# A change to a kernel

A Trainium2 kernel in raw Bass. Each change is traced through the code before it is run; then its result is given, and at the end why.

## The inputs

From the reference program:

~~~python
kernel_name = 'mk_sandwich_d1_jaxref_r4_7f2b18'
~~~

The reference program's inputs, by name, type and shape:

~~~text
L0_attn_x: float32 [16, 1024, 256]
L0_attn_w_qkv: float32 [256, 768]
L0_attn_w_proj: float32 [256, 256]
L0_ffn_W_base: float32 [256, 256]
L0_ffn_b_base: float32 [256]
L0_ffn_Wd1: float32 [8, 256, 64]
L0_ffn_bd1: float32 [8, 64]
L0_ffn_Wd2: float32 [8, 64, 256]
L0_ffn_bd2: float32 [8, 256]
L0_ffn_Wa_down: float32 [8, 256, 64]
L0_ffn_ba_down: float32 [8, 64]
L0_ffn_Wa_up: float32 [8, 64, 256]
L0_ffn_ba_up: float32 [8, 256]
~~~

## The kernel

This version passes the check below. Parts that the changes do not touch are left out, as marked.

~~~python
from contextlib import ExitStack
import concourse.bass as bass
from concourse import mybir
F32 = mybir.dt.float32
F16 = mybir.dt.float16
U32 = mybir.dt.uint32
ALU = mybir.AluOpType
ACT = mybir.ActivationFunctionType
AX = mybir.AxisListType
class Signal:
    def __init__(self, sem, per_batch, unit=1):
        self.sem, self.per_batch, self.unit = sem, per_batch, unit
    def at(self, batch, events):
        return (batch * self.per_batch + events) * self.unit
def first(batch):
    return isinstance(batch, int) and batch == 0
def sandwich_kernel(nc, x, w_qkv, w_proj, W_base, b_base, Wd1, bd1, Wd2, bd2, Wa_down, ba_down, Wa_up, ba_up, out):
    B, N, C = x.shape
    P = 128
    T = N // P
    KC = C // P
    HEADS, M = 16, 64
    D = C // HEADS
    PAIRS = HEADS // 2
    GROUP = N // M
# ... lines 26 to 28 left out
    HALF = N // 2
# ... lines 30 to 38 left out
    with ctx:
        def sb(name, shape, dt=F32):
            return ctx.enter_context(nc.sbuf_tensor(name, shape, dt))
        def sig(name, per_batch, unit=1):
            return Signal(ctx.enter_context(nc.semaphore(name)), per_batch, unit)
        identf = sb("identf", [P, P])
        ident = sb("ident", [P, P], F16)
        onesf = sb("onesf", [P, HD2])
        sel32 = sb("sel32", [P, HD2])
        ones16 = sb("ones16", [P, P], F16)
        pool16 = sb("pool16", [P, P // GROUP], F16)
# ... lines 50 to 62 left out
        wqkv = sb("wqkv", [P, 2, KC, 3 * C], F16)
        wd1 = sb("wd1", [P, 2, KC, EH], F16)
        bd1_2 = sb("bd1_2", [2, EH], F16)
        wbase = sb("wbase", [P, 2, KC, C], F16)
        wdown = sb("wdown", [P, NE, 2, KC, HID], F16)
        bdownT = sb("bdownT", [HID, NE])
        wup = sb("wup", [HID + 1, NE, C])
        wproj = sb("wproj", [P, KC, C])
        R2 = sb("R2", [P, EP, GR])
        m2b2T = sb("m2b2T", [P, KC, NE])
        b2sq = sb("b2sq", [1, NE])
        xin = sb("xin", [P, T, C])
        xin16 = xin[:, :, :].bitcast(F16)
        xtmp = sb("xtmp", [P, T // 2, C])
        xres = sb("xres", [P, T, C])
        yout = sb("yout", [P, T, C])
        stats = sb("stats", [P, 4, T, 6])
        mv = sb("mv", [P, 4, T, 2])
# ... lines 81 to 87 stand in the diff
        QS = sb("QS", [P, PAIRS, N], F16)
        KS = sb("KS", [P, PAIRS, N], F16)
        ao = QS[:, :, :].rearrange("p a n -> p (a n)").bitcast(F32)[:, 0:T * C].rearrange("p (t c) -> p t c", t=T)
        KlB = sb("KlB", [P, PAIRS, P], F16)
        QlB = sb("QlB", [P, PAIRS, P], F16)
        KlC = sb("KlC", [P, PAIRS, M], F16)
        LB = sb("LB", [P, 2, 2, 2, P], F16)
        LC = sb("LC", [P, 2, 2, M], F16)
        V = sb("V", [P, T, PAIRS, HD2])
        E = sb("E", [P, ESLOTS, HALF])
        mx3 = sb("mx3", [P, PAIRS, 2])
        nm3 = sb("nm3", [P, 2, PAIRS])
        F3 = sb("F3", [P, PAIRS, 2], F16)
        F3T = sb("F3T", [2 * PAIRS, P], F16)
        mx1 = sb("mx1", [P, T, HEADS])
        nm1 = sb("nm1", [P, T, PAIRS, 2])
        F1 = sb("F1", [P, T, PAIRS, 4], F16)
# ... lines 105 to 121 left out
        x16 = sb("x16", [P, 2, T, C + 2], F16)
        x2T = sb("x2T", [P, 2, KC, N], F16)
        H = sb("H", [P, 2, T, EH], F16)
# ... lines 125 to 132 left out
        dsel = sb("dsel", [P, 2, KC, HID], F16)
        usel = sb("usel", [HID + 1, C])
        bsel = sb("bsel", [HID, 1])
        hid = sb("hid", [HID + 1, N])
        ringA = [ctx.enter_context(nc.psum_tensor(f"ringA{i}", [P, 512], F32)) for i in range(3)]
        ringF = [ctx.enter_context(nc.psum_tensor(f"ringF{i}", [P, 512], F32)) for i in range(2)]
        NS = [ctx.enter_context(nc.psum_tensor(f"NS{i}", [P, 512], F32)) for i in range(2)]
        KV = ctx.enter_context(nc.psum_tensor("KV", [P, 512], F32))
        USES_A = ([("pk", k) for k in range(4)] + [("kl", 0), ("ql", 0)] + [("pv", k) for k in range(4)]
                  + [("lk", k) for k in range(3)] + [("lq", k) for k in range(2)] + [("pk", k) for k in (4, 5)]
                  + [("m3", k) for k in range(4)] + [("pk", 6), ("m3", 4), ("pk", 7)]
                  + [("m3", k) for k in range(5, 16)] + [("f3", 0)])
        for k in range(16):
# ... lines 146 to 154 stand in the diff
        USES_F += [("pad", 0)] * (len(USES_F) % 2)
        USES_A += [("pad", 0)] * (-len(USES_A) % 3)
        kinds = {}
        for kind, k in USES_A + USES_F + [("sv", 3), ("ss", 3)]:
            kinds[kind] = max(kinds.get(kind, 0), k + 1)
        full = {kind: sig("full_" + kind, n) for kind, n in kinds.items()}
        freed = {kind: sig("freed_" + kind, n) for kind, n in kinds.items()}
        def bank(kind, k):
            if (kind, k) in USES_A:
                return ringA[USES_A.index((kind, k)) % 3]
            if kind == "sv":
                return (NS[0], NS[1], NS[0], KV)[k]
            if kind == "ss" and k != 1:
                return (KV, None, KV, NS[1])[k]
            return ringF[USES_F.index((kind, k)) % 2]
        def last_reader(b, kind, k):
            uses, n = (USES_A, 3) if (kind, k) in USES_A else (USES_F, 2)
            at = uses.index((kind, k))
            if kind in AHEAD:
# ... lines 174 to 177 left out
            while uses[at - n][0] == "pad" or last and uses[at - n][0] in AHEAD:
                at -= n
            kind, k = uses[at - n]
            return freed[kind], b + 1 if kind in AHEAD else b, k + 1
        s_load = sig("weights_loaded", 1, 16)
        s_const = sig("constants_copied", 1, 16)
        s_set = sig("setup_step", 1)
        s_setp = sig("setup_step_pool", 1)
        s_fold = sig("fold_rows_made", 1)
        s_amax = sig("magnitudes", 1)
        s_setpe = sig("setup_step_pe", 1)
        s_apart = ctx.enter_context(nc.semaphore("apart"))
        x_in = sig("x_loaded", 1, 16)
        x_res = sig("x_residual_loaded", 1, 16)
        y_out = sig("y_stored", 1, 16)
        st_done = [sig(f"stats{i}", 2 * T) for i in range(4)]
        rs_done = [sig(f"rstd{i}", 4) for i in range(4)]
# ... lines 195 to 200 stand in the diff
        l_hi = sig("landmark_hi", 2)
        s2_full = sig("s2_full", 1)
        k2 = sig("k2", 5)
        k2e = sig("k2e", 1)
        k2b = sig("k2b", 2)
        k2t_full = sig("k2t_full", 2)
        k2t_blk = sig("k2t_blk", 2)
        ct_full = sig("ct_full", 1)
        cb_full = sig("cb_full", 1)
        dm = sig("dm", 4)
        a0_full = sig("a0_full", 1)
        a0_done = sig("a0_done", 1)
        m3_step = sig("m3_step", 4)
# ... lines 214 to 254 left out
        assert o <= ESLOTS * HALF
# ... lines 256 to 258 left out
        b1hi = small[0:2, EH:2 * EH].bitcast(F16)[:, 0:EH]
# ... lines 260 to 278 left out
        def _(sp):
            load = lambda dst, src: sp.dma_start(dst, src).then_inc(s_load.sem, 16)
            sp.dma_start(xin[:, :, :], x[0, :, :].rearrange("(t p) c -> p t c", p=P)).then_inc(x_in.sem, 16)
            load(f_qkv, chan(w_qkv))
            load(f_base, chan(W_base))
            for k in range(KC):
                load(f_d1[:, k, :].rearrange("p (e h) -> p e h", e=NE), Wd1[:, k * P:(k + 1) * P, :].rearrange("e p h -> p e h"))
                load(f_dn[:, k, :].rearrange("p (e h) -> p e h", e=NE), Wa_down[:, k * P:(k + 1) * P, :].rearrange("e p h -> p e h"))
            load(wproj[:, :, :], chan(w_proj))
            for r in range(2):
                load(f_b1[r:r + 1, :], bd1.rearrange("(a e) h -> a (e h)", a=1))
            load(f_w2, Wd2.rearrange("(q e) h c -> (e h) q c", e=2))
            load(f_b2, bd2)
            load(f_bd, ba_down)
# ... lines 293 to 298 stand in the diff
            sp.dma_start(KS[96:96 + 2 * PAIRS, :, :], KS[0:2 * PAIRS, :, :]).then_inc(s_const.sem, 16)
            sp.wait_ge(s_set.sem, DVE_SETUP)
            tok = lambda t: t.rearrange("(t p) c -> p t c", p=P)
            def residual(b):
                if not first(b):
                    sp.wait_ge(y_done.sem, y_done.at(b - 1, 2))
                    sp.sem_inc(s_apart, 1)
                sp.dma_start(xres[:, :, :], tok(x[b, :, :])).then_inc(x_res.sem, 16)
            def store(b):
# ... lines 308 to 316 stand in the diff
                    if j == 2:
                        if not first(b):
                            sp.wait_ge(x1_done.sem, x1_done.at(b - 1, 2))
                            sp.sem_inc(s_apart, 1)
                    sp.wait_ge(freed["pk"].sem, freed["pk"].at(b, 2 * j + 2))
                    sp.sem_inc(s_apart, 1)
                    S = KS if j < 2 else QS
                    for q in range(4):
                        for a, part in enumerate((0, 1, 0)):
                            sp.dma_start(S[32 * a:32 * a + 32, 4 * (j % 2) + q, :],
                                         stage[32 * q:32 * q + 32, j % 2, part, :]).then_inc(stk[j].sem, 16)
                sp.wait_ge(freed["f3"].sem, freed["f3"].at(b, 1))
                sp.sem_inc(s_apart, 1)
                sp.dma_start(QlB[96:96 + 2 * PAIRS, :, :], F3T[:, :].unsqueeze(1).to_broadcast([2 * PAIRS, PAIRS, P]))\
                    .then_inc(fold3.sem, 16)
# ... lines 332 to 337 stand in the diff
            body(0, True)
            body(1, True)
            with sp.Fori(2, B - 1) as b:
                body(b, True)
            body(B - 1, False)
            store(B - 1)
            sp.wait_ge(y_out.sem, y_out.at(B - 1, 1))
        @block.gpsimd
        def _(pool):
            made = [0]
            def step(ins):
                made[0] += 1
                ins.then_inc(s_setp.sem, 1)
# ... lines 351 to 353 left out
            step(pool.memset(pool16[:, :], 1.0 / GROUP))
            step(affine(pool, pool16[:, :], ALU.is_ge, 0.0, 0, [[-GROUP, P // GROUP]], 1))
            step(affine(pool, pool16[:, :], ALU.is_ge, 0.0, GROUP - 1, [[GROUP, P // GROUP]], -1))
# ... lines 357 to 369 left out
            def inverse_std(b, i, eps):
                pool.wait_ge(st_done[i].sem, st_done[i].at(b, 2 * T))
                pool.sem_inc(s_apart, 1)
                pool.tensor_scalar(vtmp[:, i, :], mv[:, i, :, 1], eps[:, 0:1], None, ALU.add).then_inc(rs_done[i].sem, 1)
                pool.wait_ge(rs_done[i].sem, rs_done[i].at(b, 1))
                pool.sem_inc(s_apart, 1)
                pool.tensor_tensor(rstd[:, i, :], vtmp[:, i, :], neg_half[:, :].to_broadcast([P, T]), ALU.pow).then_inc(rs_done[i].sem, 1)
                pool.wait_ge(rs_done[i].sem, rs_done[i].at(b, 2))
                pool.sem_inc(s_apart, 1)
                pool.tensor_tensor(vtmp[:, i, :], mv[:, i, :, 0], rstd[:, i, :], ALU.mult).then_inc(rs_done[i].sem, 1)
                pool.wait_ge(rs_done[i].sem, rs_done[i].at(b, 3))
                pool.sem_inc(s_apart, 1)
                pool.tensor_scalar(nmr[:, i, :], vtmp[:, i, :], -1.0, None, ALU.mult).then_inc(rs_done[i].sem, 1)
                pool.wait_ge(rs_done[i].sem, rs_done[i].at(b, 4))
                pool.sem_inc(s_apart, 1)
# ... lines 385 to 387 left out
            def norm1(b):
                inverse_std(b, 0, eps_ln)
                for g in range(2):
                    if g:
                        pool.wait_ge(xhi.sem, xhi.at(b, 1))
                        pool.sem_inc(s_apart, 1)
                        pool.wait_ge(xlo.sem, xlo.at(b, 1))
                        pool.sem_inc(s_apart, 1)
                    else:
                        if not first(b):
                            pool.wait_ge(xhi.sem, xhi.at(b - 1, 2))
                            pool.sem_inc(s_apart, 1)
# ... lines 400 to 402 left out
                    pool.wait_ge(xhi.sem, xhi.at(b, g + 1))
                    pool.sem_inc(s_apart, 1)
                    pool.tensor_tensor(xin16[:, g * G:(g + 1) * G, C:2 * C], xtmp[:, :, :],
                                       xin16[:, g * G:(g + 1) * G, 0:C], ALU.subtract).then_inc(xlo.sem, 1)
            def kernel2_blocks(b):
                if not first(b):
                    pool.wait_ge(x2lo.sem, x2lo.at(b - 1, 2))
                    pool.sem_inc(s_apart, 1)
                pool.wait_ge(k2.sem, k2.at(b, 5))
                pool.sem_inc(s_apart, 1)
# ... lines 413 to 415 left out
                pool.sem_inc(s_apart, 1)
# ... lines 417 to 419 left out
                pool.sem_inc(s_apart, 1)
# ... lines 421 to 425 left out
            def norm2(b):
                inverse_std(b, 2, eps_ln)
                if not first(b):
                    pool.wait_ge(y_out.sem, y_out.at(b - 1, 1))
                    pool.sem_inc(s_apart, 1)
                for t in range(T):
                    affine_norm(yout[:, t, :], xres[:, t, :], 2, t).then_inc(xn2.sem, 1)
                for g in range(2):
                    pool.wait_ge(x2hi.sem, x2hi.at(b, g + 1))
                    pool.sem_inc(s_apart, 1)
                    pool.tensor_tensor(x16[:, 1, g * G:(g + 1) * G, 0:C], yout[:, g * G:(g + 1) * G, :],
                                       x16[:, 0, g * G:(g + 1) * G, 0:C], ALU.subtract).then_inc(x2lo.sem, 1)
            def ffn_residual(b):
# ... lines 439 to 441 left out
                for g in range(2):
                    pool.wait_ge(yn.sem, yn.at(b, (g + 1) * G))
                    pool.sem_inc(s_apart, 1)
                    pool.tensor_tensor(yout[:, g * G:(g + 1) * G, :], yout[:, g * G:(g + 1) * G, :],
                                       xres[:, g * G:(g + 1) * G, :], ALU.add).then_inc(y_done.sem, 1)
            def body(b, more):
                if not first(b):
                    norm2(b - 1)
                kernel2_blocks(b)
                if more:
                    norm1(b + 1)
                if not first(b):
# ... lines 454 to 480 left out
            body(B - 1, False)
            norm2(B - 1)
            ffn_residual(B - 1)
        @block.scalar
        def _(act):
            A = nc.scalar.activation
            act.wait_ge(s_setp.sem, POOL_FOLD)
            A(KS[0:2 * PAIRS, :, :], fsel.unsqueeze(2).to_broadcast([2 * PAIRS, PAIRS, N]), ACT.Copy).then_inc(s_fold.sem, 1)
            def take(b, kind, k):
                act.wait_ge(full[kind].sem, full[kind].at(b, k + 1))
                return bank(kind, k)
            def halves1(b, groups):
# ... lines 493 to 506 stand in the diff
                        act.wait_ge(stk[j - 2].sem, stk[j - 2].at(b, 12))
                    for h in range(2):
                        k = 2 * j + h
                        A(stage[:, j % 2, 0, h * HALF:(h + 1) * HALF], take(b, "pk", k)[:, :], ACT.Copy)\
                            .then_inc(pk_hi.sem, 1)
            def landmarks(b):
                for n, kind in enumerate(("kl", "ql")):
                    ps = take(b, kind, 0)[:, 0:2 * M].rearrange("p (g m) -> p g m", g=2)
                    if n == 0:
                        A(LC[:, 0, :, :], ps, ACT.Copy)
                    for h in range(2):
                        ins = A(LB[:, n, 0, :, h * M:(h + 1) * M], ps, ACT.Identity, scale=head_mask[:, h:h + 1])
                    ins.then_inc(l_hi.sem, 1)
            def landmark_stack(b):
                for k in range(2):
                    A(KlB[0:96, :, :].rearrange("p (g q) n -> p q g n", g=2)[:, 2 * k:2 * k + 2, :, :],
                      take(b, "lk", k)[0:96, :].rearrange("p (q g n) -> p q g n", q=2, g=2), ACT.Copy).then_inc(freed["lk"].sem, 1)
                A(KlC[0:96, :, :].rearrange("p (g q) m -> p q g m", g=2),
                  take(b, "lk", 2)[0:96, :].rearrange("p (q g m) -> p q g m", q=4, g=2), ACT.Copy).then_inc(freed["lk"].sem, 1)
                for k in range(2):
                    A(QlB[0:96, :, :].rearrange("p (g q) n -> p q g n", g=2)[:, 2 * k:2 * k + 2, :, :],
                      take(b, "lq", k)[0:96, :].rearrange("p (q g n) -> p q g n", q=2, g=2), ACT.Copy).then_inc(freed["lq"].sem, 1)
            def values(b):
                for k in range(4):
                    A(V[:, 2 * k:2 * k + 2, :, :], take(b, "pv", k)[:, :].rearrange("p (t a d) -> p t a d", t=2, a=PAIRS),
                      ACT.Copy).then_inc(freed["pv"].sem, 1)
            def kernel2_exp(b):
                act.wait_ge(k2.sem, k2.at(b, 2))
                A(K2c[:, :, :], K2c[:, :, :], ACT.Exp, scale=score_scale[:, 0:1]).then_inc(k2e.sem, 1)
            def kernel2_transposed(b):
                for q in range(2):
                    act.wait_ge(k2t_full.sem, k2t_full.at(b, q + 1))
                    A(Bblk[:, 4 * q:4 * q + 4, :], NS[1 - q][:, :].rearrange("p (a n) -> p a n", a=4), ACT.Copy)\
                        .then_inc(k2t_blk.sem, 1)
            def fold_rows3(b):
                A(F3T[:, :], take(b, "f3", 0)[0:2 * PAIRS, :].bitcast(F16)[:, 0:P], ACT.Copy).then_inc(freed["f3"].sem, 1)
            def fold_rows1(b):
                A(F1T, take(b, "f1", 0)[0:4 * PAIRS, :].bitcast(F16), ACT.Copy).then_inc(freed["f1"].sem, 1)
            def exp3(b, k):
                ps = take(b, "s3", k)
                if k >= ESLOTS:
                    act.wait_ge(kv_full.sem, kv_full.at(b, k - ESLOTS + 1))
                A(E[:, k % ESLOTS, :], ps[:, :], ACT.Exp, scale=score_scale[:, 0:1]).then_inc(freed["s3"].sem, 1)
            def exp1(b, k):
                ps = take(b, "s1", k)
                if k == 0:
                    act.wait_ge(kv_full.sem, kv_full.at(b, 2 * T))
                if k >= ESLOTS:
                    act.wait_ge(full["sv"].sem, full["sv"].at(b, (k - ESLOTS) // GP + 1))
                A(E[:, k % ESLOTS, :], ps[:, :], ACT.Exp, scale=score_scale[:, 0:1]).then_inc(freed["s1"].sem, 1)
            def ns_blocks(b, k):
                act.wait_ge((a0_done if k == 0 else ns_x).sem, (a0_done if k == 0 else ns_x).at(b, 1 if k == 0 else 2 * k))
                A(Ablk[0:M, :, 0:M], X[0:M, :, 0:M], ACT.Copy)
                A(Ablk[M:P, :, M:P], X[M:P, :, 0:M], ACT.Copy).then_inc(ns_a.sem, 1)
            def ns_copy(b, k):
                for q in range(2):
                    act.wait_ge(ns_b.sem, ns_b.at(b, 2 * k + q + 1))
                    A(T1[:, 4 * q:4 * q + 4, :], NS[q][:, 0:4 * XA].rearrange("p (a n) -> p a n", a=4), ACT.Copy)\
                        .then_inc(ns_t.sem, 1)
            def attn_out(b, ks):
                for k in ks:
                    A(ao[:, 2 * k:2 * k + 2, :], take(b, "pr", k)[:, :].rearrange("p (t c) -> p t c", t=2), ACT.Copy)\
                        .then_inc(freed["pr"].sem, 1)
            def halves2(b, groups):
                if not first(b):
                    act.wait_ge(full["gr"].sem, full["gr"].at(b - 1, EP))
                for g in groups:
                    act.wait_ge(xn2.sem, xn2.at(b, 4 * g + 4))
                    A(x16[:, 0, 4 * g:4 * g + 4, 0:C], yout[:, 4 * g:4 * g + 4, :], ACT.Copy).then_inc(x2hi.sem, 1)
            def transposed2(b):
                for part, kind in ((0, "x2h"), (1, "x2l")):
                    for k in range(4):
                        A(x2T[:, part, k // 2, (k % 2) * HALF:(k % 2 + 1) * HALF], take(b, kind, k)[:, :], ACT.Copy)\
                            .then_inc(freed[kind].sem, 1)
                A(xsum[:, :], take(b, "xs", 0)[:, 0:KC], ACT.Copy).then_inc(freed["xs"].sem, 1)
            def hidden(b, t):
                A(H[:, 0, t, :], take(b, "h", t)[:, :], ACT.Relu).then_inc(h_hi.sem, 1)
            def adapter(b):
                for k in range(2):
                    if k == 0:
                        act.wait_ge(sel.sem, sel.at(b, 3))
                    A(hid[0:HID, k * HALF:(k + 1) * HALF], take(b, "dn", k)[0:HID, :], ACT.Relu,
                      scale=scale_w[0:HID, 3:4], bias=bsel[:, 0:1]).then_inc(freed["dn"].sem, 1)
            def ffn_out(b, k):
                A(yout[:, 2 * k:2 * k + 2, :], take(b, "ff", k)[:, :].rearrange("p (t c) -> p t c", t=2), ACT.Copy)\
                    .then_inc(freed["ff"].sem, 1)
            def body(b, more):
                ffn = not first(b)
# ... lines 595 to 620 left out
                for k in range(5):
                    ns_copy(b, k)
                    if ffn and k == 4:
                        adapter(b - 1)
                    if 1 <= k < 4:
                        exp1(b, 2 * k - 2)
                        exp1(b, 2 * k - 1)
                    ns_blocks(b, k + 1)
                    if k == 3:
                        exp1(b, 6)
                        exp1(b, 7)
                    if more and k < 2:
                        halves1(b + 1, (k,))
                if ffn:
                    for k in range(4):
# ... lines 636 to 650 stand in the diff
                body(b, True)
            body(B - 1, False)
            halves2(B - 1, (0, 1))
            transposed2(B - 1)
            for t in range(T):
                hidden(B - 1, t)
            adapter(B - 1)
            for k in range(4):
                ffn_out(B - 1, k)
        @block.tensor
        def _(pe):
            MM = nc.tensor.matmul
            TR = nc.tensor.transpose
# ... lines 664 to 673 left out
            for q in range(EP):
                for k in range(KC):
                    MM(ringF[0][:, q * P:(q + 1) * P], f_w2T[:, k, q, :], f_w2T[:, k, q, :], start=k == 0, stop=k == KC - 1)
            for q in range(EP):
                for k in range(KC):
                    MM(ringF[1][:, q * NE:(q + 1) * NE], f_w2T[:, k, q, :], b2T[:, k, :], start=k == 0, stop=k == KC - 1)
            for k in range(KC):
                ins = MM(NS[1][0:1, 0:NE], onesf[:, 0:1], b2s[:, k, :], start=k == 0, stop=k == KC - 1)
            ins.then_inc(s_setpe.sem, 1)
            PASSES = ((0, 0), (1, 0), (0, 1))
            def three(dst, left, right):
                n = 0
                for k in range(KC):
                    for a, c in PASSES:
                        ins = MM(dst, left(a, k), right(c, k), start=n == 0, stop=n == 3 * KC - 1)
                        n += 1
                return ins
            def done(ins, kind):
                ins.then_inc(full[kind].sem, 1)
            def get(b, kind, k):
                reader, batch, events = last_reader(b, kind, k)
# ... lines 695 to 718 stand in the diff
                    ps = get(b, "lk", k)
                    for i in range(2):
                        q = 2 * k + i
                        for a, part in enumerate((0, 0, 1)):
                            ins = MM(ps[32 * a:32 * a + 32, i * 2 * P:(i + 1) * 2 * P], ident[:, 32 * q:32 * q + 32],
                                     LB[:, 0, part, :, :].rearrange("p g n -> p (g n)"), start=True, stop=True)
                    done(ins, "lk")
                ps = get(b, "lk", 2)
                for q in range(4):
                    for a, part in enumerate((0, 1, 0)):
                        ins = MM(ps[32 * a:32 * a + 32, q * P:(q + 1) * P], ident[:, 32 * q:32 * q + 32],
                                 LC[:, part, :, :].rearrange("p g m -> p (g m)"), start=True, stop=True)
                done(ins, "lk")
                pe.wait_ge(freed["ql"].sem, freed["ql"].at(b, 1))
                for k in range(2):
                    ps = get(b, "lq", k)
                    for i in range(2):
                        q = 2 * k + i
                        for a, part in enumerate((0, 0, 1)):
                            ins = MM(ps[32 * a:32 * a + 32, i * 2 * P:(i + 1) * 2 * P], ident[:, 32 * q:32 * q + 32],
                                     LB[:, 1, part, :, :].rearrange("p g n -> p (g n)"), start=True, stop=True)
                    done(ins, "lq")
            def tokens(b, ks):
# ... lines 742 to 753 stand in the diff
                    ps = get(b, kind, 0)
                    for g in range(2):
                        ins = three(ps[:, g * M:(g + 1) * M], lambda a, kc: wqkv[:, a, kc, c0 + g * P:c0 + (g + 1) * P],
                                    lambda a, kc: xlT[:, a, kc, :])
                    done(ins, kind)
                for k in range(4):
# ... lines 760 to 766 stand in the diff
            def kernel2_scores(b):
                pe.wait_ge(freed["lk"].sem, freed["lk"].at(b, 3))
                pe.wait_ge(freed["lq"].sem, freed["lq"].at(b, 2))
                if not first(b):
                    pe.wait_ge(th_done.sem, th_done.at(b - 1, 3))
                for p in range(PAIRS):
                    ins = MM(NS[0][:, p * M:(p + 1) * M], QlB[0:96, p, :], KlC[0:96, p, :], start=True, stop=True)
                ins.then_inc(s2_full.sem, 1)
            def kernel2_transpose(b):
                pe.wait_ge(k2b.sem, k2b.at(b, 1))
                if not first(b):
                    pe.wait_ge(th_done.sem, th_done.at(b - 1, 4))
# ... lines 779 to 785 left out
            def first_iterate(b):
                pe.wait_ge(dm.sem, dm.at(b, 3))
                MM(NS[1][:, 256:256 + PAIRS], Wt[0:PAIRS, 0, :], identf[0:PAIRS, 0:PAIRS],
                   start=True, stop=True).then_inc(cb_full.sem, 1)
                pe.wait_ge(k2b.sem, k2b.at(b, 2))
                for p in range(PAIRS):
                    ins = MM(NS[0][:, p * M:(p + 1) * M], Bblk[:, p, :], K2Tc[:, p, :], start=True, stop=True)
                ins.then_inc(a0_full.sem, 1)
            def maxima3(b, k):
# ... lines 795 to 799 left out
                ps = get(b, "m3", k)
                done(MM(ps[:, :], QlB[0:96, p, :], KS[0:96, p, h * HALF:(h + 1) * HALF], start=True, stop=True), "m3")
            def maxima1(b, k):
# ... lines 803 to 805 left out
                ps = get(b, "m1", k)
                for i in range(4):
                    p = 4 * h + i
                    ins = MM(ps[:, i * P:(i + 1) * P], QS[0:96, p, t * P:(t + 1) * P], KlB[0:96, p, :], start=True, stop=True)
                done(ins, "m1")
            def fold3_transpose(b):
                pe.wait_ge(m3_step.sem, m3_step.at(b, 4))
                done(TR(get(b, "f3", 0)[0:2 * PAIRS, :].bitcast(F16)[:, 0:P], F3[:, :, :].rearrange("p a j -> p (a j)"),
                        ident[:, :]), "f3")
            def fold1_transpose(b):
                pe.wait_ge(m1_step.sem, m1_step.at(b, 3))
                ps = get(b, "f1", 0)[0:4 * PAIRS, :].bitcast(F16)
                for t in range(T):
                    ins = TR(ps[:, t * P:(t + 1) * P], F1[:, t, :, :].rearrange("p a j -> p (a j)"), ident[:, :])
                done(ins, "f1")
            def scores3(b, k):
# ... lines 822 to 824 left out
                ps = get(b, "s3", k)
                rows = 96 + 2 * PAIRS
                for j in range(GP):
                    p = g * GP + j
                    ins = MM(ps[:, j * P:(j + 1) * P], KS[0:rows, p, t * P:(t + 1) * P], QlB[0:rows, p, :], start=True, stop=True)
                done(ins, "s3")
            def sum_values(b, k):
                g, t = k // T, k % T
                pe.wait_ge(freed["s3"].sem, freed["s3"].at(b, k + 1))
                if k == 0:
                    pe.wait_ge(freed["pv"].sem, freed["pv"].at(b, 4))
                    if not first(b):
                        pe.wait_ge(w_done.sem, w_done.at(b - 1, 3))
                for i in range(2):
                    for j in range(GP):
                        p = g * GP + j
                        ins = MM(KV[32 * j:32 * j + 32, (2 * g + i) * P:(2 * g + i + 1) * P], onesf[:, :] if i else V[:, t, p, :],
# ... lines 842 to 849 left out
            def scores1(b, k):
# ... lines 851 to 853 left out
                ps = get(b, "s1", k)
                done(MM(ps[:, :], KlB[:, p, :], QS[:, p, h * HALF:(h + 1) * HALF], start=True, stop=True), "s1")
            def ns_first(b, k):
# ... lines 857 to 860 left out
                for q in range(2):
                    for p in range(4 * q, 4 * q + 4):
                        ins = MM(NS[q][:, (p % 4) * XA:(p % 4 + 1) * XA], Ablk[:, p, :], X[:, p, :], start=True, stop=True)
                    ins.then_inc(ns_full.sem, 1)
            def ns_second(b, k):
                for q in range(2):
                    pe.wait_ge(ns_t.sem, ns_t.at(b, 2 * k + q + 1))
                    for p in range(4 * q, 4 * q + 4):
                        ins = MM(NS[q][:, (p % 4) * XA:(p % 4 + 1) * XA], Bblk[:, p, :], T1[:, p, :], start=True, stop=True)
                    ins.then_inc(ns_full.sem, 1)
            def thin(b, i, with_ffn):
# ... lines 872 to 877 left out
                for p in range(PAIRS):
                    left = K2blk if i == 3 else Ablk
                    right = X[:, p, M:XA] if i == 0 else Z[:, i - 1, p, :]
                    ins = MM(NS[i % 2][:, p * D:(p + 1) * D], left[:, p, :], right, start=True, stop=True)
# ... lines 882 to 885 left out
            def tiled(dst, left, i):
                for j in range(GP):
                    ins = MM(dst[32 * j:32 * j + 32, :], left(j), E[:, (GP * i + j) % ESLOTS, :], start=True, stop=True)
                return ins
            def sum_exponentials(b, i):
# ... lines 891 to 895 left out
                done(tiled(bank("ss", i), lambda j: sel32[:, :], i), "ss")
            def attend(b, i):
# ... lines 898 to 903 left out
                done(tiled(bank("sv", i), lambda j: Yblk[:, (i % 2) * GP + j, :], i), "sv")
            def output_projection(b, ks):
                for k in ks:
                    if k % 2 == 0:
                        pe.wait_ge(freed["sv"].sem, freed["sv"].at(b, 2 + k))
                    ps = get(b, "pr", k)
                    for i in range(2):
                        t = 2 * k + i
                        for kc in range(KC):
                            ins = MM(ps[:, i * C:(i + 1) * C], svT[:, kc, t * P:(t + 1) * P], wproj[:, kc, :],
                                     start=kc == 0, stop=kc == KC - 1)
                    done(ins, "pr")
            def transpose2(b, part, k):
                ready = (x2hi, x2lo)[part]
                if k == 0:
                    pe.wait_ge(ready.sem, ready.at(b, 2))
                kind = ("x2h", "x2l")[part]
                ps = get(b, kind, k)
                for i in range(4):
                    ins = MM(ps[:, i * P:(i + 1) * P], x16[:, part, 4 * (k % 2) + i, (k // 2) * P:(k // 2 + 1) * P],
                             ident[:, :], start=True, stop=True)
                done(ins, kind)
            def channel_sums(b):
                ps = get(b, "xs", 0)
                for k in range(KC):
                    n = 0
                    for t in range(T):
                        for part in range(2):
                            ins = MM(ps[:, k:k + 1], x16[:, part, t, k * P:(k + 1) * P], ones16[:, 0:1],
                                     start=n == 0, stop=n == 2 * T - 1)
                            n += 1
                done(ins, "xs")
            def hidden(b, t):
                if t == 0:
                    pe.wait_ge(freed["x2h"].sem, freed["x2h"].at(b, 4))
                ps = get(b, "h", t)
                MM(ps[:, :], ones16[0:2, :], bd1_2[:, :], start=True, stop=False)
                n = 0
                for kc in range(KC):
                    for a, c in PASSES:
                        ins = MM(ps[:, :], x2T[:, a, kc, t * P:(t + 1) * P], wd1[:, c, kc, :], start=False, stop=n == 5)
                        n += 1
                done(ins, "h")
            def gram(b, q, tiles):
                if q == 0 and 0 in tiles:
                    pe.wait_ge(freed["h"].sem, freed["h"].at(b, T))
                ps = get(b, "gr", q) if 0 in tiles else bank("gr", q)
                own = slice(q * P, (q + 1) * P)
                for t in tiles:
                    first, last = t == 0, t == T - 1
                    for i, (a, dst, src) in enumerate((
# ... lines 955 to 957 left out
                        ins = MM(dst, H[:, a, t, own], src, start=first and i == 0, stop=last and i >= 4, skip_group_check=True)
                if T - 1 in tiles:
                    done(ins, "gr")
            def losses(b):
                pe.wait_ge(ax.sem, ax.at(b, 1))
                pe.wait_ge(freed["xs"].sem, freed["xs"].at(b, 1))
                ps = get(b, "ls", 0)
                MM(ps[0:1, 0:NE], onesf[:, 0:1], accx[:, :, :].rearrange("p q e -> p (q e)"), start=True, stop=False)
                for k in range(KC):
                    ins = MM(ps[0:1, 0:NE], xsum[:, k:k + 1], m2b2T[:, k, :], start=False, stop=k == KC - 1)
                done(ins, "ls")
            def adapter(b):
                pe.wait_ge(sel.sem, sel.at(b, 3))
                for k in range(2):
                    ps = get(b, "dn", k)
                    done(three(ps[0:HID, :], lambda a, kc: dsel[:, a, kc, :],
                               lambda a, kc: x2T[:, a, kc, k * HALF:(k + 1) * HALF]), "dn")
            def ffn_bank(b, k):
                if k:
                    get(b, "ff", k)
                else:
                    pe.wait_ge(freed["dn"].sem, freed["dn"].at(b, 2))
            def ffn_part(b, k, i, part):
                t = 2 * k + i
                reg = bank("ff", k)[:, i * C:(i + 1) * C]
                for n in range(2 * part, 2 * part + 2):
                    kc, (a, c) = n // 3, PASSES[n % 3]
                    if n < 3 * KC:
                        MM(reg, x2T[:, a, kc, t * P:(t + 1) * P], wbase[:, c, kc, :], start=n == 0, stop=False)
                    elif n == 3 * KC:
                        ins = MM(reg, hid[:, t * P:(t + 1) * P], usel[:, :], start=False, stop=True)
                        if i == 1:
                            done(ins, "ff")
# ... lines 991 to 995 left out
            def body(b, more):
                ffn_too = not first(b)
# ... lines 998 to 1059 left out
                    thin(b, i, ffn_too and i > 0)
                    if i == 0:
                        sum_exponentials(b, 1)
                attend(b, 0)
                for k in range(8, 11):
                    scores1(b, k)
                attend(b, 1)
                for k in range(11, 14):
                    scores1(b, k)
                sum_exponentials(b, 2)
                for k in range(14, 16):
                    scores1(b, k)
                attend(b, 2)
# ... lines 1073 to 1085 stand in the diff
            body(1, True)
            with pe.Fori(2, B - 1) as b:
                body(b, True)
            body(B - 1, False)
            for part in range(2):
                for k in range(4):
                    transpose2(B - 1, part, k)
            channel_sums(B - 1)
            for t in range(T):
                hidden(B - 1, t)
            for q in range(EP):
                gram(B - 1, q, range(T))
            losses(B - 1)
# ... lines 1099 to 1102 left out
        def _(dve):
# ... lines 1104 to 1111 left out
            def token_statistics(b, i, src, ready, per, tiles):
                for t in tiles:
                    if t % per == 0:
                        dve.wait_ge(ready.sem, ready.at(b, t // per + 1))
                    V_.bn_stats(stats[:, i, t, :], src[:, t, :]).then_inc(st_done[i].sem, 1)
            def aggregate(b, i):
                dve.wait_ge(st_done[i].sem, st_done[i].at(b, T))
                dve.sem_inc(s_apart, 1)
# ... lines 1120 to 1123 left out
            step(V_.tensor_copy(ident[:, :], identf[:, :]))
# ... lines 1125 to 1186 left out
            step(V_.tensor_scalar(b2sq[:, :], NS[1][0:1, 0:NE], float(N), None, ALU.mult))
            assert made[0] == DVE_SETUP, made[0]
            def take(b, kind, k):
                dve.wait_ge(full[kind].sem, full[kind].at(b, k + 1))
                return bank(kind, k)
            def statistics(b, i, src, ready, per):
                token_statistics(b, i, src, ready, per, range(T))
# ... lines 1194 to 1200 left out
            def pooled(b):
                dve.wait_ge(xl_hi.sem, xl_hi.at(b, 1))
                V_.tensor_tensor(xlT[:, 1, :, :], take(b, "pl", 0)[:, 0:P].rearrange("p (k m) -> p k m", k=KC),
                                 xlT[:, 0, :, :], ALU.subtract).then_inc(freed["pl"].sem, 1)
            def staged(b, ks):
                for k in ks:
                    j, h = k // 2, k % 2
                    dve.wait_ge(pk_hi.sem, pk_hi.at(b, k + 1))
                    cols = slice(h * HALF, (h + 1) * HALF)
                    V_.tensor_tensor(stage[:, j % 2, 1, cols], bank("pk", k)[:, :], stage[:, j % 2, 0, cols],
                                     ALU.subtract).then_inc(freed["pk"].sem, 1)
            def landmarks(b):
                for n, kind in enumerate(("kl", "ql")):
                    dve.wait_ge(l_hi.sem, l_hi.at(b, n + 1))
                    ps = bank(kind, 0)[:, 0:2 * M].rearrange("p (g m) -> p g m", g=2)
# ... lines 1216 to 1251 left out
            def maxima3(b, k):
                V_.reduce_max(mx3[:, k // 2, k % 2:k % 2 + 1], take(b, "m3", k)[:, :], AX.X).then_inc(freed["m3"].sem, 1)
# ... lines 1254 to 1262 left out
            def maxima1(b, k):
                h, t = k // T, k % T
                V_.reduce_max(mx1[:, t, 8 * h:8 * h + 8], take(b, "m1", k)[:, :].rearrange("p (a m) -> p a m", a=8), AX.X)\
# ... lines 1266 to 1328 left out
            def invert_sums(b, i, part):
                cols = slice((i // 2) * HALF + part * HALF // 2, (i // 2) * HALF + (part + 1) * HALF // 2)
                if part == 0:
                    dve.wait_ge(full["ss"].sem, full["ss"].at(b, i + 1))
                ins = V_.reciprocal(svT[:, i % 2, cols], bank("ss", i)[:, part * HALF // 2:(part + 1) * HALF // 2])
                if part:
                    ins.then_inc(freed["ss"].sem, 1)
            def attended(b, i):
                half = svT[:, i % 2, (i // 2) * HALF:(i // 2 + 1) * HALF]
                dve.wait_ge(freed["ss"].sem, freed["ss"].at(b, i + 1))
                V_.tensor_tensor(half, half, take(b, "sv", i)[:, :], ALU.mult).then_inc(freed["sv"].sem, 1)
            def hidden(b, t):
                dve.wait_ge(h_hi.sem, h_hi.at(b, t + 1))
                V_.scalar_tensor_tensor(out=H[:, 1, t, :], in0=bank("h", t)[:, :], scalar=0.0, in1=H[:, 0, t, :],
# ... lines 1343 to 1352 left out
            def gram(b, q):
                if q == 0:
                    if not first(b):
# ... lines 1356 to 1358 left out
                V_.tensor_tensor_reduce(out=take(b, "gr", q)[:, 0:GR], in0=bank("gr", q)[:, 0:GR], in1=R2[:, q, :], scale=1.0, scalar=0.0,
# ... lines 1360 to 1366 left out
            def route(b):
                V_.scalar_tensor_tensor(out=negl[:, :], in0=take(b, "ls", 0)[0:1, 0:NE], scalar=-1.0, in1=b2sq[:, :],
                                        op0=ALU.mult, op1=ALU.subtract).then_inc(freed["ls"].sem, 1)
                dve.wait_ge(freed["ls"].sem, freed["ls"].at(b, 1))
                dve.sem_inc(s_apart, 1)
                V_.max(top8[:, :], negl[:, :]).then_inc(rt.sem, 1)
                dve.wait_ge(rt.sem, rt.at(b, 1))
                dve.sem_inc(s_apart, 1)
                V_.max_index(idx8[:, :], top8[:, :], negl[:, :]).then_inc(rt.sem, 1)
                dve.wait_ge(rt.sem, rt.at(b, 2))
                dve.sem_inc(s_apart, 1)
# ... lines 1378 to 1382 left out
            def body(b, more):
                ffn = not first(b)
                pooled(b)
# ... lines 1386 to 1402 left out
                for k in range(16):
# ... lines 1404 to 1410 left out
                    if more and k in (1, 3, 5, 7):
                        token_statistics(b + 1, 0, xin, x_in, T, range(k - 1, k + 1))
                    if more and k == 8:
# ... lines 1414 to 1460 left out
                statistics(b, 1, ao, freed["pr"], 2)
# ... lines 1462 to 1497 left out
~~~

## The check

Each version is built for the chip and then run in the instruction-level simulator with its race detector on. The run must end, and the outputs must be finite and agree with the reference within bounds. A version can fail by a data race, a semaphore race, a deadlock, NaN or inf, wrong values, a read of memory that it has not written, or a refusal by the build. The simulator fills memory that was never written with NaN and refuses most reads of bytes that still belong to an earlier tile. The race detector takes semaphore waits and drains, with what follows from them, as order. Queue order serves between TensorE's matmuls and transposes, except in the row-tile case below; on another engine it does not order a compute instruction's write after an earlier compute instruction's read, whatever the distance. It also counts as data races, when nothing orders them, two engines on one PSUM bank and 32-partition quadrant, reads included; two matmuls from different row tiles of one tiling mode into one bank and quadrant; and two Pool instructions in which different Q7 cores both read or both write the same 16 partitions, the cores being counted from each operand's start partition. A wait on an engine's compute instruction covers its earlier compute instructions. Most reads of SBUF or PSUM bytes last written under another tensor's name are refused, padding included.

## Change 1, to the kernel above

~~~diff
--- before.py
+++ after.py
@@ -81,7 +81,7 @@
         rstd = sb("rstd", [P, 4, T])
         nmr = sb("nmr", [P, 4, T])
         vtmp = sb("vtmp", [P, 4, T])
-        xT = sb("xT", [P, 2, KC, N], F16)
+        xT = sb("xT", [P, T, 2, KC, P], F16)
         xlT = sb("xlT", [P, 2, KC, M], F16)
         stage = sb("stage", [P, 2, 2, N], F16)
         svT = stage[:, :, :, :].rearrange("p a b n -> p (a b n)").bitcast(F32).rearrange("p (k n) -> p k n", k=KC)
@@ -146,9 +146,8 @@
             USES_A += [("m1", k), ("s3", k)]
         USES_A += [("f1", 0)]
         USES_A += [("s1", k) for k in range(8)] + [("ss", 1)] + [("s1", k) for k in range(8, 16)]
-        USES_A += [("pr", 0), ("pr", 1)] + [("xTh", k) for k in range(4)] + [("pr", 2), ("pr", 3)]
-        USES_A += [("xTl", k) for k in range(4)] + [("pl", 0)]
-        AHEAD = ("xTh", "xTl", "pl")
+        USES_A += [("pr", k) for k in range(4)] + [("pl", 0)]
+        AHEAD = ("pl",)
         USES_F = ([("x2h", k) for k in range(4)] + [("x2l", k) for k in range(4)] + [("xs", 0), ("h", 0)]
                   + [("h", k) for k in range(1, T)] + [("gr", k) for k in range(EP)] + [("ls", 0)]
                   + [("dn", k) for k in range(2)] + [("ff", k) for k in range(4)])
@@ -195,6 +194,7 @@
         xn1 = sig("xn1", 2)
         xhi = sig("xhi", 2)
         xlo = sig("xlo", 2)
+        xt_in = sig("x_transposed", 2, 16)
         xl_hi = sig("xl_hi", 1)
         pk_hi = sig("pk_hi", 8)
         stk = [sig(f"stack{j}", 12, 16) for j in range(4)]
@@ -293,6 +293,12 @@
             load(wup[0:HID, :, :], Wa_up.rearrange("e r c -> r e c"))
             load(wup[HID:HID + 1, :, :], ba_up.rearrange("(a e) c -> a e c", a=1))
             load(f_bb, b_base.rearrange("(a c) -> a c", a=1))
+            def first_transposes():
+                for g in range(2):
+                    sp.wait_ge(xlo.sem, xlo.at(0, g + 1))
+                    sp.dma_start_transpose(xT[:, 4 * g:4 * g + 4, :, :, :].rearrange("p t a k n -> p (t a k) n"),
+                                           xin16[:, 4 * g:4 * g + 4, :].rearrange("p t c -> p (t c)")).then_inc(xt_in.sem, 16)
+            first_transposes()
             sp.wait_ge(s_setp.sem, POOL_CONSTS)
             sp.dma_start(KlB[96:128, :, :], KlB[0:4 * PAIRS, :, :]).then_inc(s_const.sem, 16)
             sp.wait_ge(s_fold.sem, 1)
@@ -308,9 +314,22 @@
                 sp.wait_ge(y_done.sem, y_done.at(b, 2))
                 sp.sem_inc(s_apart, 1)
                 sp.dma_start(tok(out[b, :, :]), yout[:, :, :]).then_inc(y_out.sem, 16)
+            def transposes(b):
+                if not first(b):
+                    sp.wait_ge(full["pk"].sem, full["pk"].at(b - 1, 8))
+                    sp.sem_inc(s_apart, 1)
+                    sp.wait_ge(full["pv"].sem, full["pv"].at(b - 1, 4))
+                    sp.sem_inc(s_apart, 1)
+                for g in range(2):
+                    sp.wait_ge(xlo.sem, xlo.at(b, g + 1))
+                    sp.sem_inc(s_apart, 1)
+                    sp.dma_start_transpose(xT[:, 4 * g:4 * g + 4, :, :, :].rearrange("p t a k n -> p (t a k) n"),
+                                           xin16[:, 4 * g:4 * g + 4, :].rearrange("p t c -> p (t c)")).then_inc(xt_in.sem, 16)
             def body(b, more):
                 if more:
                     sp.wait_ge(full["pl"].sem, full["pl"].at(b, 1))
+                    sp.sem_inc(s_apart, 1)
+                    sp.wait_ge(xt_in.sem, xt_in.at(b, 2))
                     sp.sem_inc(s_apart, 1)
                     sp.dma_start(xin[:, :, :], tok(x[b + 1, :, :])).then_inc(x_in.sem, 16)
                 for j in range(4):
@@ -332,6 +351,8 @@
                 sp.wait_ge(freed["f1"].sem, freed["f1"].at(b, 1))
                 sp.sem_inc(s_apart, 1)
                 sp.dma_start(QS[96:128, :, :], F1T.unsqueeze(1).to_broadcast([4 * PAIRS, PAIRS, N])).then_inc(fold1.sem, 16)
+                if more:
+                    transposes(b + 1)
                 if not first(b):
                     store(b - 1)
                 residual(b)
@@ -493,14 +514,9 @@
                 for g in groups:
                     act.wait_ge(xn1.sem, xn1.at(b, g + 1))
                     A(xin16[:, 4 * g:4 * g + 4, 0:C], xtmp[:, :, :], ACT.Copy).then_inc(xhi.sem, 1)
-            def transposed1(b, part):
-                kind = ("xTh", "xTl")[part]
-                for k in range(4):
-                    A(xT[:, part, k // 2, (k % 2) * HALF:(k % 2 + 1) * HALF], take(b, kind, k)[:, :], ACT.Copy)\
-                        .then_inc(freed[kind].sem, 1)
-                if part:
-                    A(xlT[:, 0, :, :], take(b, "pl", 0)[:, 0:P].rearrange("p (k m) -> p k m", k=KC), ACT.Copy)\
-                        .then_inc(xl_hi.sem, 1)
+            def pooled(b):
+                A(xlT[:, 0, :, :], take(b, "pl", 0)[:, 0:P].rearrange("p (k m) -> p k m", k=KC), ACT.Copy)\
+                    .then_inc(xl_hi.sem, 1)
             def staged(b, js):
                 for j in js:
                     if j >= 2:
@@ -636,15 +652,11 @@
                         ffn_out(b - 1, k)
                 for k in range(ESLOTS, 2 * ESLOTS):
                     exp1(b, k)
-                attn_out(b, (0, 1))
+                attn_out(b, range(4))
                 if more:
-                    transposed1(b + 1, 0)
-                attn_out(b, (2, 3))
-                if more:
-                    transposed1(b + 1, 1)
+                    pooled(b + 1)
             halves1(0, (0, 1))
-            for part in range(2):
-                transposed1(0, part)
+            pooled(0)
             body(0, True)
             body(1, True)
             with act.Fori(2, B - 1) as b:
@@ -695,24 +707,17 @@
                 if not (isinstance(batch, int) and batch < 0):
                     pe.wait_ge(reader.sem, reader.at(batch, events))
                 return bank(kind, k)
-            def transpose1(b, part):
-                ready, kind = ((xhi, "xTh"), (xlo, "xTl"))[part]
-                pe.wait_ge(ready.sem, ready.at(b, 2))
-                for k in range(4):
-                    ps = get(b, kind, k)
-                    c0 = part * C + (k // 2) * P
-                    for i in range(4):
-                        ins = MM(ps[:, i * P:(i + 1) * P], xin16[:, 4 * (k % 2) + i, c0:c0 + P], ident[:, :], start=True, stop=True)
-                    done(ins, kind)
-                if part:
-                    ps = get(b, "pl", 0)
-                    for k in range(KC):
-                        for t in range(T):
-                            for h in range(2):
-                                ins = MM(ps[:, k * M + 8 * t:k * M + 8 * t + 8],
-                                         xin16[:, t, h * C + k * P:h * C + (k + 1) * P], pool16[:, :],
-                                         start=h == 0, stop=h == 1)
-                    done(ins, "pl")
+            def pool_tokens(b):
+                pe.wait_ge(xhi.sem, xhi.at(b, 2))
+                pe.wait_ge(xlo.sem, xlo.at(b, 2))
+                ps = get(b, "pl", 0)
+                for k in range(KC):
+                    for t in range(T):
+                        for h in range(2):
+                            ins = MM(ps[:, k * M + 8 * t:k * M + 8 * t + 8],
+                                     xin16[:, t, h * C + k * P:h * C + (k + 1) * P], pool16[:, :],
+                                     start=h == 0, stop=h == 1)
+                done(ins, "pl")
             def landmark_stacks(b):
                 pe.wait_ge(freed["kl"].sem, freed["kl"].at(b, 1))
                 for k in range(2):
@@ -742,12 +747,11 @@
                 for k in ks:
                     j, h = k // 2, k % 2
                     c0 = (C if j < 2 else 0) + (j % 2) * P
-                    ps = get(b, "pk", k) if k else bank("pk", 0)
+                    ps = get(b, "pk", k)
                     done(three(ps[:, :], lambda a, kc: wqkv[:, a, kc, c0:c0 + P],
-                               lambda a, kc: xT[:, a, kc, h * HALF:(h + 1) * HALF]), "pk")
+                               lambda a, kc: xT[:, 4 * h:4 * h + 4, a, kc, :]), "pk")
             def project(b):
-                pe.wait_ge(freed["xTh"].sem, freed["xTh"].at(b, 4))
-                pe.wait_ge(freed["xTl"].sem, freed["xTl"].at(b, 4))
+                pe.wait_ge(xt_in.sem, xt_in.at(b, 2))
                 tokens(b, range(4))
                 pe.wait_ge(freed["pl"].sem, freed["pl"].at(b, 1))
                 for kind, c0 in (("kl", C), ("ql", 0)):
@@ -760,7 +764,7 @@
                     ps = get(b, "pv", k)
                     for i in range(2):
                         t = 2 * k + i
-                        ins = three(ps[:, i * C:(i + 1) * C], lambda a, kc: xT[:, a, kc, t * P:(t + 1) * P],
+                        ins = three(ps[:, i * C:(i + 1) * C], lambda a, kc: xT[:, t, a, kc, :],
                                     lambda a, kc: wqkv[:, a, kc, 2 * C:3 * C])
                     done(ins, "pv")
                 landmark_stacks(b)
@@ -1073,13 +1077,10 @@
                 sum_exponentials(b, 3)
                 output_projection(b, (0, 1))
                 attend(b, 3)
-                if more:
-                    transpose1(b + 1, 0)
                 output_projection(b, (2, 3))
                 if more:
-                    transpose1(b + 1, 1)
-            for part in range(2):
-                transpose1(0, part)
+                    pool_tokens(b + 1)
+            pool_tokens(0)
             pe.wait_ge(s_set.sem, DVE_SETUP)
             pe.wait_ge(s_const.sem, 32)
             body(0, True)
~~~

### Trace

1. Hunks in order.
- `xT` becomes `[P, T, 2, KC, P]` F16, with the same element count as before.
- `USES_A` loses `xTh` and `xTl`; `AHEAD` is now only `pl`. Ring positions at the end of the list and the padding move.
- New semaphore `xt_in`, two events of 16 per batch.
- SP gains `first_transposes()` in the prologue.
- SP gains `transposes(b)`, and a wait on `xt_in` before `xin` is reloaded.
- SP calls `transposes(b + 1)` after the `QS[96:128]` DMA.
- ACT's `transposed1` shrinks to `pooled`.
- ACT's end of body is now `attn_out(b, range(4))`, then `pooled(b + 1)`.
- PE's `transpose1` shrinks to `pool_tokens`.
- PE's `tokens` uses `get` for every k and indexes `xT` anew; `project` waits on `xt_in`.
- The `pv` matmuls index `xT` anew.
- PE's end of body and prologue call `pool_tokens`.

2. Shapes. `bn_stats`, the `[P, 512]` banks and `HALF` give N=1024, T=8; the `pl` slice `k*M` within `0:P` gives KC=2, C=256. Old xT holds 2·2·1024 = 4096 fp16 per partition; new 8·2·2·128 = 4096. No growth.

3. Transpose mapping. The source `xin16[:, 4*g:4*g+4, :]` is [128, 4, 512], flat 2048 columns. The destination `"p t a k n -> p (t a k) n"` is [128, 16, 128]. Column block j of a token tile is `a*256 + k*128`, since hi lies in `0:C` and lo in `C:2C`. The block order t, a, k matches the destination order, so block j lands as xT[p, t, a, k, n] = xin16[n, t, a·256+k·128+p], which is what the identity matmuls produced.

4. Legality. The Trainium skill's DMA page asks for HWDGE, a 2-byte dtype, an SBUF destination, partitions in multiples of 16 and 32-byte alignment. SP issues it, F16 is 2 bytes, there are 128 partitions, and the g=1 destination starts 4·512·2 = 4096 bytes in. It lists SBUF to SBUF among the forms. All printed transposes come from SP, so two streams never overlap; the corruption warning concerns different streams. These conditions are met.

5. Matmul operands. `xT[:, 4*h:4*h+4, a, kc, :]` is [128, 4, 128] with strides 512 and 1, while the output is `ps[:, :]`, [128, 512]. Is a two-level moving pattern into a flat output refused? The free sizes are equal at 512, within one bank, and the partition dim is dim 0 alone. An operand carries step and count pairs for later dims. Element order t then n equals token order h·512 + (t−4h)·128 + n. No printed hardware rule rejects it; only a builder demand for identical ranks would, and none is printed. `xT[:, t, a, kc, :]` is a plain [128, 128] stationary operand.

6. Ring positions. The first list has 36 entries: 4 pk, 2 kl/ql, 4 pv, 3 lk, 2 lq, 2 pk, 4 m3, pk, m3, pk, 11 m3, f3, with `("m3", 4)` counted once. Thirty-two m1/s3 make 68, f1 69, eight s1 77, ss 78, eight s1 86. Now pr sits at 86..89 (banks 2, 0, 1, 2), `pl` at 90 (bank 0), and two pads at 91 and 92; the total is 93, a multiple of three.

7. Who frees each bank. pr0: `uses[83]`, an s1. pr2: `uses[85]`, s1 15. pr3: `uses[86]`, pr0. `pl`: `uses[87]`, pr1. pk0: `uses[-3]` = `pl`. pk1: a pad, so the walk steps to `uses[-5]` = pr2. pk2: a pad, then `uses[-4]` = pr3. With pr1: `uses[84]`, an s1, every predecessor on its bank is named. The pk0 wait is new and needed, because `project` waits on freed `pl` only after `tokens(b, range(4))`; the line `ps = get(b, "pk", k)` supplies it. Lines 174-177, which shift the batch at the wrap, are left out. In the passing version pk2 wrapped onto `pl` in the same way (index 98, bank 2) without another preceding wait in `project`, so the wrap path for an AHEAD kind was already exercised, in the last batch as well.

8. First trip. For batch 0, pk0 gets freed `pl` at batch −1+1 = 0, event 1, from DVE `pooled(0)`. pk1 and pk2 have batch −1 and wait for nothing, as no earlier pr exists. `pool_tokens(0)` likewise has batch −1.

9. Is `pool16` ready for `pool_tokens(0)`, which runs before the `s_set` wait? It waits `xlo.at(0, 2)`, a Pool compute instruction later than the pool16 steps, and a wait on a compute instruction covers the engine's earlier compute instructions. `ident` is no longer read there.

10. Writers and readers of xin16. ACT writes hi, `xhi` reaches Pool, Pool writes lo and raises `xlo`. SP waits `xlo.at(b, g + 1)` before each half, so both parts are ordered. The next load waits `full["pl"]` and `xt_in.at(b, 2)`; the latter is 32 per batch, both DMAs complete. The Trainium skill warns that partial sums of two DMAs sharing a semaphore say nothing, but no wait uses event 1. Closed by `sp.wait_ge(xt_in.sem, xt_in.at(b, 2))`.

11. Readers of xT against the overwrite. `transposes(b+1)` waits `full["pk"].at(b, 8)` and `full["pv"].at(b, 4)`, the end of all matmuls on xT for batch b. For b+1=2 that is pk 16 and pv 8. The PE wait for batch b precedes those counts, so the next increments of `xt_in` are ordered after PE's earlier wait.

12. Deadlock in the prologue? SP now blocks on `xlo(0)` before issuing the constant DMAs. `xlo(0)` needs `x_in`, issued first, DVE statistics, ACT `halves1(0)` after `POOL_FOLD`, and Pool `norm1(0)`. The only printed wait for `s_const` is PE's `pe.wait_ge(s_const.sem, 32)`, later than `pool_tokens(0)`. Weight loads are all issued before the block. Pool's lines around `norm1(0)` and most of DVE's setup are left out; nothing printed makes a cycle.

13. Deadlock in the loop? In body(b) SP waits for `xlo(b+1)` before `store(b-1)` and `residual(b)`. Pool runs `norm2(b-1)`, `kernel2_blocks(b)`, `norm1(b+1)`; `norm2(b-1)` needs `y_out(b-2)`, stored in SP's body(b−1). ACT's `halves1(b+1, ...)` falls at k=0 and 1 of the inverse loop, where `exp1(b, 0)` needs the f1 DMA, already issued. `residual(b)` serves the residual addition after `attn_out(b)`, so it is not upstream of `xlo(b+1)`. The next x load was issued at the start of SP's body. No cycle appears.

14. End of body. PE does pr0, pr1, `attend(b, 3)`, pr2, pr3, `pl`. pr3 waits ACT's freed pr0; ACT takes pr 0..3 in order, then `pl`. These orders agree. With `more` false, `pl` is absent on both sides.

15. Orders lost with the removed waits. `project` used to wait on ACT's `xTl` copies, which also covered `attn_out`. pk0 now waits DVE's freed `pl`, which follows `xl_hi` from ACT's `pooled`, itself after `attn_out`. The same ACT history is covered. `svT` shares `stage`, and ACT's staged writes still follow a pk done after the output projection.

16. Weighing. No race, stale bank or cycle was found. The riskiest accesses are the crossbar write over xT, closed by the `full["pk"]` and `full["pv"]` waits, and pk0 on `pl`'s bank, closed by `get`. The remaining risk is the build refusing the transpose form or the two-level moving operand, or a hidden prologue wait. The forecast is a pass.

Verdict before the run: it passes the check (chance of passing: 71 in 100).

### Result

The version passed the check. It also gave the right result on a Trainium2 chip.

## Why change 1 passed

A near version failed with a data race:

~~~text
PsumBankConflict: PSUM bank conflict (core 0): PE WRITE(ringA0) and the earlier DVE READ(ringA0) both use PSUM bank 0, partitions 0-31, and nothing orders them: the earlier instruction is DVE instruction #78 and engine PE is only synchronized with DVE instructions through #77.
Prior Instruction I-7595 : DVE TensorTensor wait:S[full_pl]>=1 out=[dt.float16@xlT_set+128:[[256, 128], [1, 128]]] in=[dt.float32@ringA0_set:[[512, 128], [1, 128]], dt.float16@xlT_set:[[256, 128], [1, 128]]] op=AluOpType.subtract  update:S[freed_pl]++1
[cut]
~~~

From that version to this one:

~~~diff
--- before.py
+++ after.py
@@ -748,5 +748,5 @@
                     j, h = k // 2, k % 2
                     c0 = (C if j < 2 else 0) + (j % 2) * P
-                    ps = get(b, "pk", k) if k else bank("pk", 0)
+                    ps = get(b, "pk", k)
                     done(three(ps[:, :], lambda a, kc: wqkv[:, a, kc, c0:c0 + P],
                                lambda a, kc: xT[:, 4 * h:4 * h + 4, a, kc, :]), "pk")
~~~

The change moves `("pl", 0)` to index 90 of `USES_A`, which is `ringA[0]`. With two pads the list has 93 entries, so the next use of that bank is `("pk", 0)` at index 0. Before the change pk0 followed an `xTl` use there, and `project` waited for freed `xTl` first, so the bare `bank("pk", 0)` was safe. Those waits are gone, and `project` waits for freed `pl` only after `tokens(b, range(4))`.

The protecting line is `ps = get(b, "pk", k)`. It makes PE wait for freed `pl`, which the DVE subtraction in `pooled` raises after reading the bank.

The near version kept `bank("pk", 0)` for k = 0. Its message names PE's write to `ringA0` and the DVE read that updates `freed_pl`, with PE synchronized only through DVE #77 while the read is #78. The PE write is likely the first pk0 matmul; the printed part does not identify it.

The deciding rule is the check's: two engines on one PSUM bank and quadrant need an order. The Trainium skill's PSUM page makes the same demand, since colliding accesses raise an error on the chip. The chip run of the near version: not run.

The trace in hindsight. The forecast was right. Step 7 decided it: pk0's predecessor is `pl`, and `get` adds the only wait for freed `pl` ahead of that write. The near version's message confirms the pair on `ringA0`. The recount gives 91 uses, two pads, 93 in all, with `pl` at 90.



Steps 7 and 8 rested on lines 174-177, left out, for the batch at the wrap; step 12 rested on unseen Pool and DVE setup lines. The pass settles that the prologue ends and that the build takes the crossbar form of step 4 and the two-level moving operand of step 5. The chip's right result supports the mapping of step 3.

To carry over. When uses are removed from a rotating PSUM ring, recompute which use now precedes each one across the wrap, and check that every use which skips the ring's wait is still covered by another wait before its first write.
